# Low-rank-adapted cross-attention and quantised convolutional feed-forward over sixteen groups

A Trainium2 kernel in raw Bass, and a series of changes to it. Each change is traced through the code, then its result is given.

The kernel takes 64 sequences in 16 groups of four, and each engine walks the same grid of steps, 32 halves to a group. In one step a group runs `attend` while the next group's `project` and the earlier groups' `finish` are interleaved half by half. PE fills the two alternating banks `psU` with 26 units per group: two transposes of `XIN`, then Q, K and V tiles for four quads. ACT and DVE move the units into `XT`, `QM`, `KT` and `V`, and DVE, ACT and Pool share the softmax, the normalisation and the quantised feed-forward. Semaphores whose thresholds are counted per group order the group work: `unit_full` and `unit_free` for the units, and others such as `y_done`, `x2_done` and `fin_done` for the later stages.

## The inputs

The reference program's inputs, by name, type and shape:

~~~text
x: float32 [64, 128, 256]
ctx_768: float32 [64, 128, 192]
L0_xattn_Wq: float32 [256, 1024]
L0_xattn_Wk: float32 [192, 1024]
L0_xattn_Wv: float32 [192, 1024]
L0_xattn_Wo: float32 [1024, 256]
L0_xattn_bo: float32 [256]
L0_xattn_q_down: float32 [256, 32]
L0_xattn_q_up: float32 [32, 1024]
L0_xattn_q_alpha: float32 [1]
L0_xattn_k_down: float32 [192, 32]
L0_xattn_k_up: float32 [32, 1024]
L0_xattn_k_alpha: float32 [1]
L0_xattn_v_down: float32 [192, 32]
L0_xattn_v_up: float32 [32, 1024]
L0_xattn_v_alpha: float32 [1]
L0_xattn_o_down: float32 [1024, 32]
L0_xattn_o_up: float32 [32, 256]
L0_xattn_o_alpha: float32 [1]
L0_xattn_Wk_ipa: float32 [192, 1024]
L0_xattn_Wv_ipa: float32 [192, 1024]
L0_ffn_w1: float32 [1024, 256]
L0_ffn_conv_w: float32 [1024, 1, 3]
L0_ffn_conv_b: float32 [1024]
L0_ffn_w2: float32 [256, 1024]
~~~

## The kernel

This version passes the check below. Parts that the changes do not touch are left out, as marked.

~~~python
from contextlib import ExitStack
import concourse.bass as bass
from concourse import mybir
F32 = mybir.dt.float32
F32R = mybir.dt.float32r
BF16 = mybir.dt.bfloat16
ALU = mybir.AluOpType
ACT = mybir.ActivationFunctionType
AX = mybir.AxisListType
P = 128
SEQS, TOK, DM = 64, 128, 256
CD = 192
HEADS, DH = 16, 64
ID = HEADS * DH
RANK = 32
IPA = 4
ORG = TOK - IPA
HID = 1024
NB = 4
GROUPS = SEQS // NB
T = NB * TOK
PAIRS = HEADS // 2
QUADS = HEADS // 4
CHUNKS = QUADS * NB
HALVES = 2 * CHUNKS
CT = HID // P
LN_EPS = 1e-5
CLIP = 1e-5
MAGIC = 12582912.0
UNITS = 2 + 6 * QUADS
U_Q, U_K, U_V = (0, 3), (1, 4), (2, 5)
N_STATS, N_VAR, N_POW, N_NORM = 0, 2, 3, 5
N_XT = 8
N_CSPLIT = 10
N_Q, N_K, N_V = (10, 14), (11, 15), (13, 16)
N_QUAD = (0, 8, 16, 23)
PROJECT_HALVES = N_V[1] + N_QUAD[-1] + 2
M_X2 = (4, 6)
M_STATS = 7
M_POW, M_NORM = 8, 9
M_QT, M_BC1 = 12, 13
M_F1 = 14
M_HMAX = M_F1 + 11
# ... lines 44 to 46 left out
FINISH_HALVES = M_F2[1] + 2
class At:
    def __init__(self, off, reg=None, lo=None, hi=None):
        self.off, self.reg = off, reg
        self.lo, self.hi = (off, off) if reg is None else (lo, hi)
    def shift(self, k):
        return At(self.off + k, self.reg, self.lo + k, self.hi + k)
    def exists(self, first=0):
        return self.lo >= first and self.hi < GROUPS
    def count(self, per, k):
        return per * self.off + k if self.reg is None else self.reg * per + (per * self.off + k)
def chunk_at(g, s):
    return (g.shift(-1), s + CHUNKS) if s < 0 else (g, s)
def quad_at(n):
    return N_QUAD.index(n) if n in N_QUAD else None
def need(eng, sem, value):
    if isinstance(value, int) and value <= 0:
        return
    eng.wait_ge(sem, value)
def run_groups(eng, steps):
    for g in (0, 1):
        for n in range(HALVES):
            steps(At(g), n)
    with eng.Fori(2, GROUPS - 1) as reg:
        for n in range(HALVES):
            steps(At(0, reg, 2, GROUPS - 2), n)
    for g in (GROUPS - 1, GROUPS, GROUPS + 1):
        for n in range(HALVES):
            steps(At(g), n)
def program(nc, x, ctxT, cipaT, Wq, Wk, Wv, Wo, bo, q_downT, q_up, k_downT, k_up, v_downT, v_up, o_downT, o_up,
            alphas, Wk_ipa, Wv_ipa, w1T, conv_w, conv_b, w2T, out):
    with ExitStack() as ctx:
        def sb(name, shape, dt=F32):
            return ctx.enter_context(nc.sbuf_tensor(name, shape, dt))
        def sem(name):
            return ctx.enter_context(nc.semaphore(name))
        WQ = [sb(f"WQ{i}", [P, 2, ID], F32R) for i in "hl"]
        WK = [sb(f"WK{i}", [P, ID], F32R) for i in "hl"]
        WKR = [sb(f"WKR{i}", [P, ID], F32R) for i in "hl"]
        WV = [sb(f"WV{i}", [P, ID], F32R) for i in "hl"]
        WVR = [sb(f"WVR{i}", [P, ID], F32R) for i in "hl"]
        WO = sb("WO", [P, PAIRS, DM])
        W1 = sb("W1", [P, 2, HID], BF16)
        W2 = sb("W2", [P, CT, DM], BF16)
        KIPA = sb("KIPA", [P, PAIRS, SEQS * IPA])
        BO = sb("BO", [P, DM])
        CW = sb("CW", [P, CT, 3])
        CB = sb("CB", [P, CT])
        WD = sb("WD", [P, 2])
        IDF = sb("IDF", [P, P])
        IDB = sb("IDB", [P, P], BF16)
        ONES = sb("ONES", [P, P])
        HALF = sb("HALF", [P, NB])
        XIN = sb("XIN", [P, NB, DM])
        CRAW = sb("CRAW", [P, T])
        RRAW = sb("RRAW", [P, T])
        XT = [sb(f"XT{i}", [P, 2, T], F32R) for i in "hl"]
        CTH = [sb(f"CT{i}", [P, T], F32R) for i in "hl"]
        CTR = sb("CTR", [P, T], F32R)
        QM = sb("QM", [P, PAIRS, 2, T])
        KT = sb("KT", [P, PAIRS, NB, TOK])
        V = sb("V", [P, NB, ID])
        SM = [sb(f"SM{i}", [P, 4, TOK]) for i in range(2)]
        PT = sb("PT", [P, 4, TOK])
        OT = [sb(f"OT{i}", [P, 2, TOK]) for i in range(2)]
        MX = [sb(f"MX{i}", [P, 8]) for i in range(2)]
        SU = [sb(f"SU{i}", [P, 8]) for i in range(2)]
        RC = [sb(f"RC{i}", [P, 8]) for i in range(2)]
        XRES = sb("XRES", [P, NB, DM])
        X2 = sb("X2", [P, NB, DM])
        Q1T = sb("Q1T", [P, 2, T], BF16)
        BC = sb("BC", [P, T])
        GB = [sb(f"GB{i}", [P, NB, TOK]) for i in range(4)]
        H = sb("H", [P, CT, T])
        BS = [sb(f"BS{i}", [P, NB, 6]) for i in range(2)]
        MV = [sb(f"MV{i}", [P, NB, 2]) for i in range(2)]
        VE = [sb(f"VE{i}", [P, NB]) for i in range(2)]
        RS = [sb(f"RS{i}", [P, NB]) for i in range(2)]
        AM = [sb(f"AM{i}", [P, NB]) for i in range(2)]
        AR = [sb(f"AR{i}", [P, NB]) for i in range(2)]
        AS = [sb(f"AS{i}", [P, NB]) for i in range(2)]
        AD = [sb(f"AD{i}", [P, NB]) for i in range(2)]
        SMALL = sb("SMALL", [P, 8])
        IDLE = [sb(f"IDLE{i}", [P, QUADS + 1]) for i in range(2)]
# ... lines 131 to 133 left out
        OUTT = H[:, 0:NB, T // 2:T]
        DIAG, HM = GB[0], GB[1]
        PS = ctx.enter_context(nc.psum_tensor("PS", [P, 8, 512], F32))
# ... lines 137 to 153 left out
        unit_full = sem("unit_full")
        unit_free = [sem(f"unit_free{i}") for i in range(2)]
        xt_high = sem("xt_high")
        c_high, c_low, c_split = sem("c_high"), sem("c_low"), sem("c_split")
        kipa_in = sem("kipa_in")
        vipa_in = [sem(f"vipa_in{q}") for q in range(QUADS)]
        s_full, max_done, sub_done, exp_done, sum_done, rec_done, p_done = (
            sem(n) for n in ("s_full", "max_done", "sub_done", "exp_done", "sum_done", "rec_done", "p_done"))
# ... lines 162 to 171 left out
        q2_scaled, q2_done = sem("q2_scaled"), sem("q2_done")
        f2_full, fin_done = sem("f2_full"), sem("fin_done")
        out_done = sem("out_done")
        vipa_dram = nc.dram_tensor("v_ipa_rows", [SEQS * IPA, ID], F32, kind="Internal").ap()
# ... lines 176 to 198 left out
        DU_O = len(du)
        DU_N = DU_O + 4
# ... lines 201 to 206 left out
        def _(sp):
            def rows(t, r, src):
                return sp.dma_start(t[0:r, :], src)
# ... lines 210 to 232 left out
            def seqs(t, g):
                v = t.rearrange("(g b) t d -> g t b d", b=NB)
                return v[g.off if g.reg is None else g.reg + g.off]
            def project(g, n):
                if n == 0:
                    need(sp, unit_full, g.count(UNITS, 2 - UNITS))
                    sp.dma_start(XIN[:], seqs(x, g)).then_inc(x_in, 16)
                    need(sp, c_split, g.count(1, 0))
                    i = g.off if g.reg is None else g.reg + g.off
                    sp.dma_start(CRAW[:], ctxT[i][0:P, :]).then_inc(c_in, 16)
                    sp.dma_start(RRAW[0:64, :], ctxT[i][P:CD, :]).then_inc(c_in, 16)
                    sp.dma_start(RRAW[64:128, :], ctxT[i][P:CD, :]).then_inc(c_in, 16)
                q = quad_at(n - N_K[0])
                if q is not None:
                    need(sp, o_full, g.count(CHUNKS, 4 * q + NB - CHUNKS))
                    rows_of = vipa_dram.rearrange("(g b j) n -> g j b n", b=NB, j=IPA)
                    i = g.off if g.reg is None else g.reg + g.off
                    sp.dma_start(V[ORG:TOK, :, 256 * q:256 * q + 256],
                                 rows_of[i][:, :, 256 * q:256 * q + 256]).then_inc(vipa_in[q], 16)
            def attend(g, n):
                if n == 12 and g.exists():
                    need(sp, x2_done, g.count(2, 0))
                    sp.dma_start(XRES[:], seqs(x, g)).then_inc(xres_in, 16)
            def finish(g, n):
                if n == FINISH_HALVES - 1:
                    sp.wait_ge(fin_done, g.count(2, 2))
                    sp.dma_start(seqs(out, g), OUTT).then_inc(out_done, 16)
            for n in range(PROJECT_HALVES):
                project(At(0), n)
            def steps(g, n):
                attend(g, n)
                if g.exists(1):
                    project(g, n + HALVES)
                if g.shift(1).exists(1):
                    project(g.shift(1), n)
                if g.shift(-2).exists():
                    finish(g.shift(-2), n + HALVES)
                if g.shift(-1).exists():
                    finish(g.shift(-1), n)
# ... lines 272 to 274 left out
        def _(pe):
            mm = pe.matmul
            pe.wait_ge(small_in, 14 * 16)
            for i in range(DU_N):
                need(pe, du_used, i - 4)
                bank = PS[:, i % 5, :]
                if i < DU_O:
# ... lines 282 to 288 left out
            pe.wait_ge(wsum, 2)
            mm(PS[:, 5, 0:2], ONES[:], SMALL[:, 4:6], start=True, stop=True).then_inc(wsum_all, 1)
            pe.wait_ge(w_in[4], 6 * 16)
            for i in range(12):
                need(pe, kv_used, i - 1)
                bank = PS[:, 6 + i % 2, :]
                if i < PAIRS:
                    mm(bank[:, 0:256], wki_raw[:, P * i:P * i + P], ci_t, start=True, stop=False)
                    mm(bank[:, 0:256], wkir_raw[0:64, P * i:P * i + P], cir_t[0:64, :], start=False, stop=True).then_inc(kv_full, 1)
                else:
                    a, c = divmod(i - PAIRS, 2)
                    mm(bank, ci_t[:, P * a:P * a + P], wvi_raw[:, 512 * c:512 * c + 512], start=True, stop=False)
                    mm(bank, cir_t[0:64, P * a:P * a + P], wvir_raw[0:64, 512 * c:512 * c + 512], start=False, stop=True).then_inc(kv_full, 1)
            def unit(g, u):
                need(pe, unit_free[u % 2], g.count(UNITS // 2, u // 2))
                return psU[u % 2]
            def project(g, n):
                if n in (N_XT, N_XT + 1):
                    k = n - N_XT
                    pe.wait_ge(ln1_done, g.count(1, 1))
                    bank = unit(g, k)
                    for b in range(NB):
                        m = pe.transpose(bank[:, TOK * b:TOK * b + TOK], XIN[:, b, P * k:P * k + P], IDF[:])
                    m.then_inc(unit_full, 1)
                for a in range(2):
                    q = quad_at(n - N_Q[a])
                    if q is not None:
                        tile = 2 * q + a
                        if tile == 0:
                            pe.wait_ge(unit_free[1], g.count(UNITS // 2, 1))
                        bank = unit(g, 2 + 6 * q + U_Q[a])
                        parts = [(w, xt, k) for k in range(2) for w, xt in ((0, 0), (0, 1), (1, 0))]
                        for i, (w, xt, k) in enumerate(parts):
                            m = mm(bank, WQ[w][:, k, P * tile:P * tile + P], XT[xt][:, k, :], start=(i == 0), stop=(i == 5))
                        m.then_inc(unit_full, 1)
                    q = quad_at(n - N_K[a])
                    if q is not None:
                        tile = slice(P * (2 * q + a), P * (2 * q + a) + P)
                        pe.wait_ge(c_split, g.count(1, 1))
                        bank = unit(g, 2 + 6 * q + U_K[a])
                        parts = [(WK[0], CTH[0]), (WK[0], CTH[1]), (WK[1], CTH[0]), (WKR[0], CTR), (WKR[1], CTR)]
                        for i, (w, c) in enumerate(parts):
                            m = mm(bank, w[:, tile], c[:], start=(i == 0), stop=(i == 4))
                        m.then_inc(unit_full, 1)
                    q = quad_at(n - N_V[a])
                    if q is not None:
                        bank = unit(g, 2 + 6 * q + U_V[a])
                        cols = slice(256 * q, 256 * q + 256)
                        parts = [(CTH[0], WV[0]), (CTH[1], WV[0]), (CTH[0], WV[1]), (CTR, WVR[0]), (CTR, WVR[1])]
                        for b in range(2):
                            tok = slice(TOK * (2 * a + b), TOK * (2 * a + b) + TOK)
                            for i, (c, w) in enumerate(parts):
                                m = mm(bank[:, 256 * b:256 * b + 256], c[:, tok], w[:, cols], start=(i == 0), stop=(i == 4))
                        m.then_inc(unit_full, 1)
            def attend(g, n):
                s, half = divmod(n, 2)
                if half == 0:
                    gc, c = chunk_at(g, s - 2)
                    if gc.exists():
                        pe.wait_ge(p_done, gc.count(CHUNKS, c + 1))
                        for h in range(4):
                            m = pe.transpose(psT[:, h, :], SM[c % 2][:, h, :], IDF[:])
                        m.then_inc(t_full, 1)
                    if g.exists():
                        q, b = divmod(s, NB)
                        if b == 0:
                            u = 2 + 6 * q
                            pe.wait_ge(unit_free[0], g.count(UNITS // 2, (u + U_K[1]) // 2 + 1))
                            pe.wait_ge(unit_free[1], g.count(UNITS // 2, (u + U_Q[1]) // 2 + 1))
                            pe.wait_ge(kipa_in, g.count(QUADS, q + 1))
                        need(pe, sub_done, g.count(CHUNKS, s))
                        for h in range(4):
                            m = mm(psS[:, h, :], QM[:, 2 * q + h // 2, h % 2, TOK * b:TOK * b + TOK],
# ... lines 362 to 364 left out
                    if gc.exists():
                        q, b = divmod(c, NB)
                        pe.wait_ge(ot_done, gc.count(CHUNKS, c + 1))
                        if q == 0 and b % 2 == 0:
                            need(pe, x2_done, gc.count(2, b // 2 - 1))
                        for a in range(2):
                            m = mm(psY[b // 2][:, b % 2, :], OT[c % 2][:, a, :], WO[:, 2 * q + a, :],
                                   start=(q == 0 and a == 0 and b % 2 == 0), stop=(q == QUADS - 1 and a == 1),
                                   skip_group_check=True)
                        m.then_inc(y_done, 1)
                else:
                    gc, c = chunk_at(g, s - 2)
                    if gc.exists():
                        q, b = divmod(c, NB)
                        pe.wait_ge(pt_done, gc.count(CHUNKS, c + 1))
                        need(pe, ot_done, gc.count(CHUNKS, c))
                        if b == 0:
                            u = 2 + 6 * q
                            pe.wait_ge(unit_free[0], gc.count(UNITS // 2, (u + U_V[0]) // 2 + 1))
                            pe.wait_ge(unit_free[1], gc.count(UNITS // 2, (u + U_V[1]) // 2 + 1))
                            pe.wait_ge(vipa_in[q], gc.count(16, 16))
                        for h in range(4):
# ... lines 387 to 390 left out
            def finish(g, n):
                if n == M_QT:
                    pe.wait_ge(q1_done, g.count(1, 1))
                    need(pe, fin_done, g.count(2, 0))
                    bank = psF.bitcast(BF16).rearrange("p (k b t) -> p k b t", k=2, b=NB)
                    for k in range(2):
# ... lines 397 to 420 left out
                for c in range(2):
                    if n == M_F2[c]:
                        if c == 0:
                            pe.wait_ge(q2_done, g.count(CT, CT))
                        else:
                            pe.wait_ge(fin_done, g.count(2, 1))
                        for b in range(2):
                            tok = slice(TOK * (2 * c + b), TOK * (2 * c + b) + TOK)
# ... lines 429 to 440 left out
            def steps(g, n):
                attend(g, n)
                if g.exists(1):
                    project(g, n + HALVES)
                if g.shift(1).exists(1):
                    project(g.shift(1), n)
                if g.shift(-2).exists():
                    finish(g.shift(-2), n + HALVES)
                if g.shift(-1).exists():
                    finish(g.shift(-1), n)
            run_groups(pe, steps)
        @block.scalar
        def _(act):
            for i, (raw, high, _, factor) in enumerate(splits):
                act.wait_ge(du_used, du_of_split[i])
                act.activation(high, raw, ACT.Identity, scale=factor).then_inc(w_high, 1)
            for i in range(12):
                act.wait_ge(kv_full, i + 1)
                bank = PS[:, 6 + i % 2, :]
                if i < PAIRS:
                    act.activation(KIPA[:, i, :], bank[:, 0:256], ACT.Identity).then_inc(kv_used, 1)
                else:
                    a, c = divmod(i - PAIRS, 2)
                    act.activation(vi_t[:, a, 512 * c:512 * c + 512], bank, ACT.Identity).then_inc(kv_used, 1)
            def project(g, n):
                if n in (N_XT, N_XT + 1):
                    k = n - N_XT
                    act.wait_ge(unit_full, g.count(UNITS, k + 1))
                    act.activation(XT[0][:, k, :], psU[k], ACT.Identity).then_inc(xt_high, 1)
                for a in range(2):
                    q = quad_at(n - N_Q[a] - 1)
                    if q is not None:
                        u = 2 + 6 * q + U_Q[a]
                        act.wait_ge(unit_full, g.count(UNITS, u + 1))
                        act.activation(QM[0:64, 2 * q + a, 0, :], psU[u % 2][0:64, :], ACT.Identity)
                        act.activation(QM[64:128, 2 * q + a, 1, :], psU[u % 2][64:128, :], ACT.Identity).then_inc(unit_free[u % 2], 1)
                    q = quad_at(n - N_K[a] - 1)
                    if q is not None:
                        u = 2 + 6 * q + U_K[a]
                        act.wait_ge(unit_full, g.count(UNITS, u + 1))
                        act.activation(KT[:, 2 * q + a, :, 0:ORG], psU[u % 2].rearrange("p (b t) -> p b t", b=NB)[:, :, 0:ORG],
                                       ACT.Identity).then_inc(unit_free[u % 2], 1)
            def attend(g, n, half_of):
                s = n // 2
                gc, c = chunk_at(g, s - 2)
                if half_of == "pt" and gc.exists():
                    act.wait_ge(t_full, gc.count(CHUNKS, c + 1))
                    act.activation(PT[:], psT, ACT.Identity).then_inc(pt_done, 1)
                if half_of == "ot" and gc.exists():
                    act.wait_ge(o_full, gc.count(CHUNKS, c + 1))
                    act.activation(OT[c % 2][:], psO, ACT.Identity).then_inc(ot_done, 1)
                if half_of == "exp" and g.exists():
                    act.wait_ge(sub_done, g.count(CHUNKS, s + 1))
                    act.activation(SM[s % 2][:], SM[s % 2][:], ACT.Exp).then_inc(exp_done, 1)
            def finish(g, n):
                if n == M_QT + 1:
                    act.wait_ge(q1t_full, g.count(1, 1))
                    act.activation(Q1T[:].rearrange("p k t -> p (k t)"), psF.bitcast(BF16), ACT.Identity).then_inc(q1t_done, 1)
                for c, m in enumerate((M_BC1 + 1, M_BC2 + 1)):
                    if n == m:
                        act.wait_ge(bc_full, g.count(2, c + 1))
                        if c == 0:
                            need(act, q2_scaled, g.count(CT, 0))
                        else:
                            act.wait_ge(g_done, g.count(CT, CT))
                        act.activation(BC[:], psF, ACT.Identity).then_inc(bc_done, 1)
                j = n - M_F1 - 1
                if 0 <= j < CT:
                    act.wait_ge(g_done, g.count(CT, j + 1))
                    if j < NB:
                        need(act, out_done, g.count(16, 0))
                    act.activation(H[:, j, :].rearrange("p (b t) -> p b t", b=NB), GB[j % 4][:], ACT.Identity,
                                   bias=CB[:, j:j + 1], scale=CW[:, j, 1:2]).then_inc(t1_done, 1)
# ... lines 514 to 518 left out
            for n in range(PROJECT_HALVES):
                if n == N_Q[0]:
                    act.wait_ge(zeroed, 2)
                project(At(0), n)
            act.wait_ge(small_in, 14 * 16)
            def steps(g, n):
                if n % 2 == 0:
                    attend(g, n, "pt")
                if g.exists(1):
                    project(g, n + HALVES)
                if g.shift(1).exists(1):
                    project(g.shift(1), n)
                if g.shift(-2).exists():
                    finish(g.shift(-2), n + HALVES)
                if g.shift(-1).exists():
                    finish(g.shift(-1), n)
                attend(g, n, "ot" if n % 2 else "exp")
            run_groups(act, steps)
        @block.vector
        def _(dve):
# ... lines 539 to 542 left out
            dve.wait_ge(small_in, 14 * 16)
            dve.tensor_scalar(SMALL[:, 0:4], SMALL[:, 0:4], 1.0 / RANK, None, ALU.mult).then_inc(wq_steps, 1)
            dve.wait_ge(wq_steps, 1)
            dve.wait_ge(w_in[0], 16)
# ... lines 547 to 549 left out
            def low_part(i):
                raw, high, lo_, factor = splits[i]
                dve.wait_ge(w_high, i + 1)
                dve.scalar_tensor_tensor(out=lo_, in0=raw, scalar=factor, in1=high.bitcast(F32),
                                         op0=ALU.mult, op1=ALU.subtract).then_inc(w_low, 1)
            for i in range(DU_N):
# ... lines 556 to 562 left out
                dve.scalar_tensor_tensor(out=raw, in0=bank, scalar=SMALL[:, k:k + 1], in1=raw,
                                         op0=ALU.mult, op1=ALU.add).then_inc(du_used, 1)
                while low < len(splits) and du_of_split[low] + 3 <= i:
                    low_part(low)
                    low += 1
            while low < len(splits):
                low_part(low)
                low += 1
            dve.wait_ge(w_in[3], 32)
            for i, raw in enumerate((w1_raw, w2_raw)):
                dve.tensor_reduce(SMALL[:, 4 + i:5 + i], raw, AX.X, ALU.add, apply_absolute_value=True).then_inc(wsum, 1)
            dve.wait_ge(wsum_all, 1)
            dve.tensor_scalar(WD[:], PS[:, 5, 0:2], 1.0 / (HID * DM), CLIP, ALU.mult, ALU.max).then_inc(wscale, 1)
            dve.wait_ge(wscale, 1)
            dve.reciprocal(SMALL[:, 6:8], WD[:]).then_inc(wscale, 1)
            dve.wait_ge(wscale, 2)
            for i, raw in enumerate((w1_raw, w2_raw)):
                dve.tensor_scalar(raw, raw, SMALL[:, 6 + i:7 + i], MAGIC, ALU.mult, ALU.add).then_inc(wq_steps, 1)
            for i, raw in enumerate((w1_raw, w2_raw)):
                dve.wait_ge(wq_steps, 2 + i)
                dve.tensor_scalar(raw, raw, MAGIC, 1.0, ALU.subtract, ALU.min).then_inc(wq_steps, 1)
            for i, (raw, w) in enumerate(((w1_raw, W1), (w2_raw, W2))):
                dve.wait_ge(wq_steps, 4 + i)
                dve.tensor_scalar(w[:].rearrange("p a n -> p (a n)"), raw, -1.0, None, ALU.max).then_inc(wscale, 1)
            dve.wait_ge(wscale, 4)
            dve.memset(QM[0:64, :, 1, :], 0.0).then_inc(zeroed, 1)
            dve.memset(QM[64:128, :, 0, :], 0.0).then_inc(zeroed, 1)
            dve.wait_ge(kv_used, 12)
            def stats(g, i, src, b):
                dve.bn_stats(BS[i][:, b, :], src[:, b, :])
            def variance(g, i, stats_sem, mv_sem, var_sem):
                dve.wait_ge(stats_sem, g.count(1, 1))
                dve.memset(IDLE[0][:, i:i + 1], 0.0)
                for b in range(NB):
                    m = dve.bn_aggr(MV[i][:, b, :], BS[i][:, b, :])
                m.then_inc(mv_sem, 1)
                dve.wait_ge(mv_sem, g.count(1, 1))
                dve.tensor_scalar(VE[i][:], MV[i][:, :, 1], LN_EPS, None, ALU.add).then_inc(var_sem, 1)
            def normalise(i, dst, src):
                for b in range(NB):
                    m = dve.tensor_scalar(dst[:, b, :], src[:, b, :], MV[i][:, b, 0:1], RS[i][:, b:b + 1],
                                          ALU.subtract, ALU.mult)
                return m
            def scales(g, i, clip, levels, worth):
                step = lambda k: dve.wait_ge(quant[i], g.count(4, k))
                step(1)
                dve.tensor_scalar(AM[i][:], AR[i][:], clip, None, ALU.max).then_inc(quant[i], 1)
                step(2)
                dve.tensor_scalar(AD[i][:], AM[i][:], worth, WD[:, i:i + 1], ALU.mult, ALU.mult)
                dve.reciprocal(AR[i][:], AM[i][:]).then_inc(quant[i], 1)
                step(3)
                dve.tensor_scalar(AS[i][:], AR[i][:], levels, None, ALU.mult).then_inc(quant[i], 1)
                step(4)
                for b in range(NB):
                    m = dve.tensor_scalar(DIAG[:, b, :], IDF[:], (AD if i == 0 else AS)[i][:, b:b + 1], None, ALU.mult)
                m.then_inc(diag_done, 1)
            def project(g, n):
                if n in (N_STATS, N_STATS + 1):
# ... lines 621 to 631 left out
                if n in (N_XT + 1, N_XT + 2):
                    k = n - N_XT - 1
                    dve.wait_ge(unit_full, g.count(UNITS, k + 1))
                    dve.wait_ge(xt_high, g.count(2, k + 1))
                    dve.tensor_tensor(XT[1][:, k, :], psU[k], XT[0][:, k, :].bitcast(F32), ALU.subtract).then_inc(unit_free[k], 1)
                for a in range(2):
                    q = quad_at(n - N_V[a] - 1)
                    if q is not None:
                        u = 2 + 6 * q + U_V[a]
                        dve.wait_ge(unit_full, g.count(UNITS, u + 1))
                        dve.tensor_copy(V[0:ORG, 2 * a:2 * a + 2, 256 * q:256 * q + 256],
                                        psU[u % 2][0:ORG, :].rearrange("p (b n) -> p b n", b=2)).then_inc(unit_free[u % 2], 1)
            def two(t, width=4):
                return t[:, :, 0:ORG], t[:, :, ORG:TOK]
# ... lines 646 to 653 left out
                    dve.wait_ge(exp_done, gc.count(CHUNKS, c + 1))
                    for i, part in enumerate(two(SM[c % 2])):
                        m = dve.tensor_reduce(SU[c % 2][:, 4 * i:4 * i + 4], part, AX.X, ALU.add)
                    m.then_inc(sum_done, 1)
                if g.exists():
                    dve.wait_ge(max_done, g.count(CHUNKS, s + 1))
                    for i, (dst, part) in enumerate(zip(two(SM[s % 2]), two(psS))):
                        shape = [P, 4, (ORG, IPA)[i]]
                        m = dve.tensor_tensor(dst, part, MX[s % 2][:, 4 * i:4 * i + 4].unsqueeze(2).broadcast_to(shape), ALU.subtract)
                    m.then_inc(sub_done, 1)
                if gc.exists():
                    dve.wait_ge(sum_done, gc.count(CHUNKS, c + 1))
                    dve.reciprocal(RC[c % 2][:], SU[c % 2][:]).then_inc(rec_done, 1)
            def finish(g, n):
                for c in range(2):
                    if n == M_F2[c] + 1:
                        dve.wait_ge(f2_full, g.count(2, c + 1))
                        for b in range(2 * c, 2 * c + 2):
                            m = dve.scalar_tensor_tensor(out=OUTT[:, b, :], in0=psF[:, DM * (b % 2):DM * (b % 2) + DM],
                                                         scalar=AD[1][:, b:b + 1], in1=X2[:, b, :], op0=ALU.mult, op1=ALU.add)
                        m.then_inc(fin_done, 1)
                for c in range(2):
                    if n == M_X2[c]:
                        dve.wait_ge(y_done, g.count(CHUNKS, CHUNKS - 2 + 2 * c))
                        dve.wait_ge(xres_done, g.count(1, 1))
                        need(dve, fin_done, g.count(2, c - 1))
                        dve.tensor_tensor(X2[:, 2 * c:2 * c + 2, :], psY[c], XRES[:, 2 * c:2 * c + 2, :], ALU.add).then_inc(x2_done, 1)
                if n == M_STATS:
                    dve.wait_ge(x2_done, g.count(2, 2))
                    for b in range(NB):
                        m = dve.bn_stats(BS[1][:, b, :], X2[:, b, :])
                    m.then_inc(ln2_stats, 1)
                    variance(g, 1, ln2_stats, ln2_mv, ln2_var)
                if n == M_NORM:
                    dve.wait_ge(ln2_rstd, g.count(1, 1))
                    normalise(1, XN2, X2).then_inc(ln2_done, 1)
                    dve.wait_ge(ln2_done, g.count(1, 1))
                    dve.tensor_reduce(AR[0][:], XN2, AX.X, ALU.max, apply_absolute_value=True).then_inc(quant[0], 1)
                if n == M_NORM + 1:
                    need(dve, h_done, g.count(CT, 0))
                    scales(g, 0, CLIP, 127.0, 1.0 / 127.0)
                    for b in range(NB):
                        m = dve.tensor_scalar(XN2[:, b, :], XN2[:, b, :], AS[0][:, b:b + 1], MAGIC, ALU.mult, ALU.add)
                    m.then_inc(q1_scaled, 1)
                    dve.wait_ge(q1_scaled, g.count(1, 1))
                    dve.tensor_scalar(Q1, XN2, MAGIC, None, ALU.subtract).then_inc(q1_done, 1)
                j = n - M_F1 - 3
                if 0 <= j < CT:
                    dve.wait_ge(th_done, g.count(CT, j + 1))
                    y = H[:, j, :].rearrange("p (b t) -> p b t", b=NB)
                    dve.scalar_tensor_tensor(out=y, in0=GB[j % 4][:], scalar=1.0, in1=y, op0=ALU.add, op1=ALU.mult).then_inc(h_done, 1)
# ... lines 705 to 741 left out
            def steps(g, n):
                if n % 2 == 0:
                    attend(g, n // 2)
                if g.shift(-2).exists():
                    finish(g.shift(-2), n + HALVES)
                if g.exists(1):
                    project(g, n + HALVES)
                if g.shift(1).exists(1):
                    project(g.shift(1), n)
                if g.shift(-1).exists():
                    finish(g.shift(-1), n)
            run_groups(dve, steps)
        @block.gpsimd
        def _(pool):
            pool.memset(IDF[:], 0.0).then_inc(ident, 1)
            pool.wait_ge(ident, 1)
            pool.affine_select(out=IDF[:], in_=IDF[:], compare_op=ALU.not_equal, fill=1.0, base=0,
                               pattern=[[-1, P]], channel_multiplier=1).then_inc(ident, 1)
            pool.wait_ge(ident, 2)
            pool.tensor_copy(IDB[:], IDF[:]).then_inc(ident, 1)
            pool.wait_ge(consts, 1)
            def carrier(g, i):
                if g.reg is not None:
                    pool.tensor_tensor(IDLE[1][:, i:i + 1], HALF[:, 0:1], HALF[:, 0:1], ALU.add)
            def project(g, n):
                if n == N_POW:
                    pool.wait_ge(ln1_var, g.count(1, 1))
                    pool.tensor_tensor(RS[0][:], VE[0][:], HALF[:], ALU.pow).then_inc(ln1_rstd, 1)
                if n == N_CSPLIT:
                    pool.wait_ge(c_in, g.count(48, 48))
                    need(pool, unit_full, g.count(UNITS, 0))
                    carrier(g, QUADS)
                    pool.tensor_copy(CTH[0][:], CRAW[:])
                    pool.tensor_copy(CTR[:], RRAW[:]).then_inc(c_high, 1)
                    pool.wait_ge(c_high, g.count(1, 1))
                    pool.tensor_tensor(CTH[1][:], CRAW[:], CTH[0][:].bitcast(F32), ALU.subtract).then_inc(c_low, 1)
                    pool.wait_ge(c_low, g.count(1, 1))
                    pool.tensor_tensor(CTR[64:128, :], RRAW[64:128, :], CTR[64:128, :].bitcast(F32), ALU.subtract).then_inc(c_split, 1)
                    pool.wait_ge(c_split, g.count(1, 1))
                q = quad_at(n - N_V[0])
                if q is not None:
                    need(pool, s_full, g.count(CHUNKS, 4 * q + NB - CHUNKS))
                    carrier(g, q)
                    src = KIPA[:, 2 * q:2 * q + 2, bass.ds(g.count(NB * IPA, 0), NB * IPA)]
                    pool.tensor_copy(KT[:, 2 * q:2 * q + 2, :, ORG:TOK],
                                     src.rearrange("p a (b j) -> p a b j", b=NB)).then_inc(kipa_in, 1)
            def attend(g, n):
                s, half = divmod(n, 2)
                gc, c = chunk_at(g, s - 1)
                if half == 1 and gc.exists():
                    pool.wait_ge(rec_done, gc.count(CHUNKS, c + 1))
                    for i, part in enumerate((SM[c % 2][:, :, 0:ORG], SM[c % 2][:, :, ORG:TOK])):
                        shape = [P, 4, (ORG, IPA)[i]]
                        m = pool.tensor_tensor(part, part, RC[c % 2][:, 4 * i:4 * i + 4].unsqueeze(2).broadcast_to(shape), ALU.mult)
                    m.then_inc(p_done, 1)
                if n == 16 and g.exists():
                    pool.wait_ge(xres_in, g.count(16, 16))
                    pool.tensor_tensor(XRES[:], XRES[:], BO[:].unsqueeze(1).broadcast_to([P, NB, DM]), ALU.add).then_inc(xres_done, 1)
            def finish(g, n):
                if n == M_POW:
                    pool.wait_ge(ln2_var, g.count(1, 1))
                    pool.tensor_tensor(RS[1][:], VE[1][:], HALF[:], ALU.pow).then_inc(ln2_rstd, 1)
                for j in range(CT):
                    if n == M_Q2 + j // 3:
                        pool.wait_ge(bc_done, g.count(2, 2))
                        if j >= 4:
                            pool.wait_ge(q2_done, g.count(CT, j - 3))
                        pool.tensor_tensor(GB[j % 4][:].rearrange("p b t -> p (b t)"), H[:, j, :], BC[:], ALU.mult).then_inc(q2_scaled, 1)
            for n in range(PROJECT_HALVES):
                if n == N_V[0]:
                    pool.wait_ge(kv_used, 12)
                    pool.wait_ge(vipa_out, 16)
                    pool.wait_ge(wscale, 4)
                project(At(0), n)
            def steps(g, n):
                if g.shift(-2).exists():
                    finish(g.shift(-2), n + HALVES)
                if g.exists(1):
                    project(g, n + HALVES)
                attend(g, n)
                if g.shift(1).exists(1):
                    project(g.shift(1), n)
                if g.shift(-1).exists():
                    finish(g.shift(-1), n)
            run_groups(pool, steps)
def kernel(**inputs):
# ... lines 828 to 846 left out
    for name, v in arrays.items():
        v = np.ascontiguousarray(v)
        feeds[f"in_{name}"] = v
        args.append(nc.dram_tensor(f"in_{name}", v.shape, mybir.dt.from_np(v.dtype), kind="ExternalInput").ap())
    args.append(nc.dram_tensor("out_y", (SEQS, TOK, DM), F32, kind="ExternalOutput").ap())
# ... lines 852 to 855 left out
~~~

## The check

Each version is built for the chip and then run in the instruction-level simulator with its race detector on. The run must end, and the outputs must be finite and agree with the reference within bounds. A version can fail by a data race (a PSUM bank conflict among them), a semaphore race, a deadlock, NaN or inf, wrong values, a read of memory that it has not written, or a refusal by the build. The simulator fills memory that was never written with NaN and refuses most reads of bytes that still belong to an earlier tile.

## Change 1, to the kernel above

~~~diff
--- before.py
+++ after.py
@@ -311,18 +311,18 @@
                         m = pe.transpose(bank[:, TOK * b:TOK * b + TOK], XIN[:, b, P * k:P * k + P], IDF[:])
                     m.then_inc(unit_full, 1)
                 for a in range(2):
-                    q = quad_at(n - N_Q[a])
-                    if q is not None:
+                    q, r = divmod(n - N_Q[a], 8)
+                    if r == 0 and 0 <= q < QUADS:
                         tile = 2 * q + a
-                        if tile == 0:
-                            pe.wait_ge(unit_free[1], g.count(UNITS // 2, 1))
+                        pe.wait_ge(unit_free[0], g.count(UNITS // 2, 1))
+                        pe.wait_ge(unit_free[1], g.count(UNITS // 2, 1))
                         bank = unit(g, 2 + 6 * q + U_Q[a])
                         parts = [(w, xt, k) for k in range(2) for w, xt in ((0, 0), (0, 1), (1, 0))]
                         for i, (w, xt, k) in enumerate(parts):
                             m = mm(bank, WQ[w][:, k, P * tile:P * tile + P], XT[xt][:, k, :], start=(i == 0), stop=(i == 5))
                         m.then_inc(unit_full, 1)
-                    q = quad_at(n - N_K[a])
-                    if q is not None:
+                    q, r = divmod(n - N_K[a], 8)
+                    if r == 0 and 0 <= q < QUADS:
                         tile = slice(P * (2 * q + a), P * (2 * q + a) + P)
                         pe.wait_ge(c_split, g.count(1, 1))
                         bank = unit(g, 2 + 6 * q + U_K[a])
~~~

The change makes PE issue the Q and K projections at every eighth half from `N_Q[a]` and `N_K[a]`, and puts two `unit_free` waits before every Q tile. Two things are to be checked: whether PE still fills the `psU` units of the last quad in the order that `unit_full` and `unit_free` count, and whether every wait there is met by work not queued behind it.

`N_QUAD` ends at 23 where the new spacing gives 24, so only quad 3 moves: Q0 to half 34, K0 to 35, Q1 to 38, K1 to 39. Its V tiles stay at 36 and 39, and in half 39 the body for `a = 1` issues K before V. Units 20 to 25 are thus filled as Q0, K0, V0, Q1, K1, V1. The Trainium skill's TensorE page has MATMULs complete in program order, so `unit_full` at u + 1 still names unit u.

`unit` asks that unit u − 2 be released. Units 18 and 19 go in halves 32 and 33. ACT releases 20 and 21 in halves 34 and 35, just after PE's fills, DVE releases 22 in half 37, and ACT releases 23 in half 38, each ahead of its successor's fill. The added waits ask 13g + 1 of each semaphore. DVE's `tensor_tensor` gives these in halves 9 and 10 from transposes of halves 8 and 9; tile 0 comes in half 10, where `unit(g, 2)` and the old wait already asked as much, and counts only rise.

Verdict: it passes the check.

Result: the version passed the check.

## Change 2, to the kernel above

~~~diff
--- before.py
+++ after.py
@@ -676,7 +676,6 @@
                     if n == M_X2[c]:
                         dve.wait_ge(y_done, g.count(CHUNKS, CHUNKS - 2 + 2 * c))
                         dve.wait_ge(xres_done, g.count(1, 1))
-                        need(dve, fin_done, g.count(2, c - 1))
                         dve.tensor_tensor(X2[:, 2 * c:2 * c + 2, :], psY[c], XRES[:, 2 * c:2 * c + 2, :], ALU.add).then_inc(x2_done, 1)
                 if n == M_STATS:
                     dve.wait_ge(x2_done, g.count(2, 2))
@@ -778,8 +777,8 @@
                     pool.wait_ge(c_low, g.count(1, 1))
                     pool.tensor_tensor(CTR[64:128, :], RRAW[64:128, :], CTR[64:128, :].bitcast(F32), ALU.subtract).then_inc(c_split, 1)
                     pool.wait_ge(c_split, g.count(1, 1))
-                q = quad_at(n - N_V[0])
-                if q is not None:
+                q, r = divmod(n - N_V[0], 8)
+                if r == 0 and 0 <= q < QUADS:
                     need(pool, s_full, g.count(CHUNKS, 4 * q + NB - CHUNKS))
                     carrier(g, q)
                     src = KIPA[:, 2 * q:2 * q + 2, bass.ds(g.count(NB * IPA, 0), NB * IPA)]
~~~

The change drops the `fin_done` wait before the `X2` write in `finish` on DVE, and spaces Pool's copies of `KIPA` into `KT` by eight halves. Two things are to be checked: whether the earlier group's reads of `X2` are still ordered before that write, and whether each `KT` copy falls after the old scores' reads and before the `kipa_in` wait that needs it.

In step `At(16)` DVE writes group 15's `X2` through `finish(g.shift(-1), n)`, at n = 4 and 6. Group 14's last reads are the operands `in1=X2[:, b, :]` of the `OUTT` instructions. That stage closes `finish` (`FINISH_HALVES = M_F2[1] + 2`), whose tail runs as `finish(g.shift(-2), n + HALVES)`, earlier in the step. There `g.exists()` is false, so the `max_done` wait and both `project` calls are skipped.

For c = 0 the dropped threshold was 2·15 − 1 = 29, the increment after the reads of b = 0 and 1. What remains is `y_done` at 254, fed by chunk 13, so by DVE work of step 15, and `xres_done` at 16, whose load waited for `x2_done` at 30. Neither follows the reads. VectorE's strict FIFO starts the reads first, but no semaphore shows their completion, so the detector sees a race on `X2`.

Pool's last `KT` copy moves from half 36 to 37. It waits for `s_full` at 16g, and PE needs `kipa_in` only at s = 12, n = 24. That place holds.

Verdict: it fails with a data race.

Result: the version failed with a data race.

~~~text
RaceCondition: Single-core race (core 0)
WRITE(X2) without proper synchronization with prior op READ(X2) which is DVE instruction #3517, but this WRITE is only synchronized with DVE instructions through #3516.
Prior Instruction I-5287 : DVE TensorScalarPtr wait:S[f2_full]>=29 out=[dt.float32@H_set+256:[[4096, 128], [1, 256]]] in=[dt.float32@PS_set+3584:[[4096, 128], [1, 256]], dt.float32@AD1_set:[[4, 128], [1, 1]], dt.float32@X2_set:[[1024, 128], [1, 256]]] op0=AluOpType.mult reverse0=False op1=AluOpType.add reverse1=False apply_transpose=False is_tensor_scalar_addr=False is_scalar_tensor_tensor=True is_tensor_tensor_scan=False negate_second_output=False 
[cut]
~~~

## Change 3, on top of change 1

~~~diff
--- before.py
+++ after.py
@@ -311,11 +311,11 @@
                         m = pe.transpose(bank[:, TOK * b:TOK * b + TOK], XIN[:, b, P * k:P * k + P], IDF[:])
                     m.then_inc(unit_full, 1)
                 for a in range(2):
-                    q, r = divmod(n - N_Q[a], 8)
-                    if r == 0 and 0 <= q < QUADS:
+                    q = quad_at(n - N_Q[a])
+                    if q is not None:
                         tile = 2 * q + a
-                        pe.wait_ge(unit_free[0], g.count(UNITS // 2, 1))
-                        pe.wait_ge(unit_free[1], g.count(UNITS // 2, 1))
+                        if tile == 0:
+                            pe.wait_ge(unit_free[1], g.count(UNITS // 2, 1))
                         bank = unit(g, 2 + 6 * q + U_Q[a])
                         parts = [(w, xt, k) for k in range(2) for w, xt in ((0, 0), (0, 1), (1, 0))]
                         for i, (w, xt, k) in enumerate(parts):
@@ -330,8 +330,8 @@
                         for i, (w, c) in enumerate(parts):
                             m = mm(bank, w[:, tile], c[:], start=(i == 0), stop=(i == 4))
                         m.then_inc(unit_full, 1)
-                    q = quad_at(n - N_V[a])
-                    if q is not None:
+                    q, r = divmod(n - N_V[a], 8)
+                    if r == 0 and 0 <= q < QUADS:
                         bank = unit(g, 2 + 6 * q + U_V[a])
                         cols = slice(256 * q, 256 * q + 256)
                         parts = [(CTH[0], WV[0]), (CTH[1], WV[0]), (CTH[0], WV[1]), (CTR, WVR[0]), (CTR, WVR[1])]
~~~

The change returns PE's Q projections to `quad_at` with the single `unit_free[1]` wait at tile 0, and issues the V projections every eight halves. Two things are to be checked: whether PE fills `psU` units in rising unit number with Q, K and V so placed, and whether DVE's copy into `V` can wait on `unit_full` in its half without PE waiting on later DVE work.

For quad 3, Q is now issued in halves 33 and 37, K in 35 and 39 as in the version it starts from, and V in 13 + 24 = 37 and 16 + 24 = 40. Half 37 holds both V0 and Q1, and the loop takes `a = 0` first, so unit 22 precedes 23. Units 20 to 25 fall in halves 33, 35, 37, 37, 39 and 40, rising, and in half 40 `project(g, n + HALVES)` issues unit 25 ahead of the next group's unit 0. At tile 0 `unit(g, 2)` asks 13g + 1 of `unit_free[0]`, beside the printed wait on `unit_free[1]`, so both halves of `XT[1]` are covered.

DVE copies V0 and V1 in halves 37 and 40, on `unit_full` 26g + 23 and 26g + 26, the same halves as PE's fills. V0 needs unit 20, which ACT frees in half 34; V1 needs unit 23, which ACT frees in half 38. PE first needs the release of V0 for K1, in half 39. In each step both engines call `attend` ahead of `project`, so no later DVE work stands in front of these fills.

Verdict: it passes the check.

Result: the version passed the check.

## Change 4, to the kernel above

~~~diff
--- before.py
+++ after.py
@@ -314,8 +314,8 @@
                     q = quad_at(n - N_Q[a])
                     if q is not None:
                         tile = 2 * q + a
-                        if tile == 0:
-                            pe.wait_ge(unit_free[1], g.count(UNITS // 2, 1))
+                        pe.wait_ge(unit_free[0], g.count(UNITS // 2, 1))
+                        pe.wait_ge(unit_free[1], g.count(UNITS // 2, 1))
                         bank = unit(g, 2 + 6 * q + U_Q[a])
                         parts = [(w, xt, k) for k in range(2) for w, xt in ((0, 0), (0, 1), (1, 0))]
                         for i, (w, xt, k) in enumerate(parts):
@@ -676,7 +676,6 @@
                     if n == M_X2[c]:
                         dve.wait_ge(y_done, g.count(CHUNKS, CHUNKS - 2 + 2 * c))
                         dve.wait_ge(xres_done, g.count(1, 1))
-                        need(dve, fin_done, g.count(2, c - 1))
                         dve.tensor_tensor(X2[:, 2 * c:2 * c + 2, :], psY[c], XRES[:, 2 * c:2 * c + 2, :], ALU.add).then_inc(x2_done, 1)
                 if n == M_STATS:
                     dve.wait_ge(x2_done, g.count(2, 2))
~~~

The change makes PE wait on both `unit_free` semaphores before every Q tile, and drops DVE's `fin_done` wait before it writes `X2`. Two things are to be checked: whether DVE's reads of `X2` for `OUTT` in the previous group are ordered before the new `X2` write without that wait, and whether the `unit_free` thresholds are reached without work that PE has yet to issue.

Group 14's `OUTT` instructions on DVE read `X2[:, b, :]`, and the second of each pair increments `fin_done`. They are the last stage of `finish`, in the tail called as `finish(g.shift(-2), n + HALVES)`. Later in step `At(16)`, `finish(g.shift(-1), n)` writes group 15's `X2`. With g = 16 neither `project` call runs and the `max_done` block is skipped, so no such wait separates the two.

The write keeps `y_done` ≥ 254, whose softmax inputs DVE made in step 15, and `xres_done` ≥ 16, which stems from `x2_done` ≥ 30, group 14's own writes. The dropped line for c = 0 asked 29, the completion of the first two reads. VectorE's queue is a strict FIFO, so the reads start first, but the detector requires a semaphore for their completion and has none.

The `unit_free` waits hold. Each asks 13g + 1, given by DVE in halves 9 and 10 from transposes of halves 8 and 9, while the first Q tile comes in half 10. The unordered overwrite of `X2` remains.

Verdict: it fails with a data race.

Result: the version failed with a data race.

~~~text
RaceCondition: Single-core race (core 0)
WRITE(X2) without proper synchronization with prior op READ(X2) which is DVE instruction #3517, but this WRITE is only synchronized with DVE instructions through #3516.
Prior Instruction I-5349 : DVE TensorScalarPtr wait:S[f2_full]>=29 out=[dt.float32@H_set+256:[[4096, 128], [1, 256]]] in=[dt.float32@PS_set+3584:[[4096, 128], [1, 256]], dt.float32@AD1_set:[[4, 128], [1, 1]], dt.float32@X2_set:[[1024, 128], [1, 256]]] op0=AluOpType.mult reverse0=False op1=AluOpType.add reverse1=False apply_transpose=False is_tensor_scalar_addr=False is_scalar_tensor_tensor=True is_tensor_tensor_scan=False negate_second_output=False 
[cut]
~~~

## Change 5, to the kernel above

~~~diff
--- before.py
+++ after.py
@@ -468,14 +468,14 @@
                     act.wait_ge(unit_full, g.count(UNITS, k + 1))
                     act.activation(XT[0][:, k, :], psU[k], ACT.Identity).then_inc(xt_high, 1)
                 for a in range(2):
-                    q = quad_at(n - N_Q[a] - 1)
-                    if q is not None:
+                    q, r = divmod(n - N_Q[a] - 1, 8)
+                    if r == 0 and 0 <= q < QUADS:
                         u = 2 + 6 * q + U_Q[a]
                         act.wait_ge(unit_full, g.count(UNITS, u + 1))
                         act.activation(QM[0:64, 2 * q + a, 0, :], psU[u % 2][0:64, :], ACT.Identity)
                         act.activation(QM[64:128, 2 * q + a, 1, :], psU[u % 2][64:128, :], ACT.Identity).then_inc(unit_free[u % 2], 1)
-                    q = quad_at(n - N_K[a] - 1)
-                    if q is not None:
+                    q, r = divmod(n - N_K[a] - 1, 8)
+                    if r == 0 and 0 <= q < QUADS:
                         u = 2 + 6 * q + U_K[a]
                         act.wait_ge(unit_full, g.count(UNITS, u + 1))
                         act.activation(KT[:, 2 * q + a, :, 0:ORG], psU[u % 2].rearrange("p (b t) -> p b t", b=NB)[:, :, 0:ORG],
@@ -592,7 +592,7 @@
                 dve.bn_stats(BS[i][:, b, :], src[:, b, :])
             def variance(g, i, stats_sem, mv_sem, var_sem):
                 dve.wait_ge(stats_sem, g.count(1, 1))
-                dve.memset(IDLE[0][:, i:i + 1], 0.0)
+                dve.memset(IDLE[0][:], 0.0)
                 for b in range(NB):
                     m = dve.bn_aggr(MV[i][:, b, :], BS[i][:, b, :])
                 m.then_inc(mv_sem, 1)
~~~

The change has ACT evacuate Q and K units at eight-half spacing, and widens DVE's memset in `variance` to all of `IDLE[0]`. Two things are to be checked: whether ACT releases each unit of the last quad through `unit_free` before PE's wait for it blocks work ACT needs, and whether the wider memset is ordered against every other access to `IDLE[0]`.

For quad 3, ACT now empties Q0, K0, Q1, K1 in halves 35, 36, 39, 40. PE's fill of unit u needs the release of u − 2: V0 (half 36) needs Q0, Q1 (37) needs K0, and V1 (39) needs Q1. In half 39 ACT's Q1 copy waits only for `unit_full` 26g + 24, filled in half 37, and n = 7 is odd, so no "pt" work precedes it. K1's release in half 40 serves the next group's unit 0, asked for in that step; the "pt" work ahead of it waits on `t_full`, which PE raises in `attend`, ahead of its `project`, and ACT calls `project(g, n + HALVES)` before `project(g.shift(1), n)`. Half 40 lies inside `range(PROJECT_HALVES)`, 41 halves. Every release needs only fills already issued.

The memset stands after `dve.wait_ge(stats_sem, g.count(1, 1))`. Four `bn_aggr` follow it in VectorE's strict FIFO, the last increments `mv_sem`, and DVE waits on that before going on. Hence the overlapping memsets of the i = 0 and i = 1 calls are separated by a completed wait, and each stores 0.0. Pool's `carrier` writes `IDLE[1]`, another tensor.

Verdict: it passes the check.

Result: the version passed the check.
